# A change to a kernel

A Trainium2 kernel in raw Bass. Each change is traced through the code before it is run; then its result is given, and at the end why.

## The inputs

From the reference program:

~~~python
kernel_name = 'mk_decoder_postln_d1_seqx_r4_e05b19'
~~~

The reference program's inputs, by name, type and shape:

~~~text
x: float32 [16, 256, 256]
ctx_1024: float32 [16, 256, 256]
L0_attn_w_attn: float32 [256, 288]
L0_attn_w_proj: float32 [256, 256]
L0_xattn_Wq: float32 [256, 256]
L0_xattn_Wkv: float32 [256, 512]
L0_xattn_Wproj: float32 [256, 256]
L0_xattn_q_gamma: float32 [16]
L0_xattn_k_gamma: float32 [16]
L0_ffn_weights: float32 [256, 256]
L0_ffn_scale: float32 [256]
L0_ffn_bias: float32 [256]
~~~

## The kernel

This version passes the check below. Parts that the changes do not touch are left out, as marked.

~~~python
import concourse.bass as bass
import concourse.mybir as mybir
from contextlib import ExitStack
F32 = mybir.dt.float32
BF16 = mybir.dt.bfloat16
ALU = mybir.AluOpType
ACT = mybir.ActivationFunctionType
AX = mybir.AxisListType
P = 128
B, T, D = 16, 256, 256
H = 16
HD = D // H
TT = T // P
DC = D // P
HC = H // DC
PARTS = 3
SLOTS = 6
Q_SLOTS = ((0, 3, 5), (1, 4), (2,))
K_SLOTS = ((0, 1, 2), (3, 4), (5,))
K_PART1, K_PART2 = 3 * HD, 5 * HD
QK_ROWS = SLOTS * HD
ROWS = QK_ROWS + 2
SCALE = HD ** -0.5
# ... lines 24 to 36 left out
qS kvS vT maxS:0 maxS:1 maxS:2 maxS:3 maxS:4 maxS:5 maxS:6 maxS:7 maxS:8 maxS:9 maxS:10 maxS:11 mS qkS:0 qkS:1 qkS:2 qkS:3 qkS:4 qkS:5 pvS:0 qkS:6 qkS:7 qkS:8 qkS:9 qkS:10 qkS:11 pvS:1 t1S:0 t1S:1 t2S t3S x1T q qX kv:0 kv:1 kX maxX:0 maxX:1 maxX:2 maxX:3 maxX:4 maxX:5 maxX:6 maxX:7 maxX:8 maxX:9 maxX:10 maxX:11 maxX:12 maxX:13 maxX:14 maxX:15 mX qkX:0 qkX:1 qkX:2 qkX:3 qkX:4 qkX:5 qkX:6 qkX:7 pvX:0 qkX:8 qkX:9 qkX:10 qkX:11 qkX:12 qkX:13 qkX:14 qkX:15 pvX:1 t1X:0 t1X:1 t2X t3X x2T ffn
""",
    "ACT": """
qS kvT kHigh qMid kMid vS mS expS:0 expS:1 expS:2 expS:3 expS:4 expS:5 otS:0 expS:6 expS:7 expS:8 expS:9 expS:10 expS:11 otS:1 t2S x1T q qSq qX qXMid kv:0 kv:1 kSq kX kXMid mX expX:0 expX:1 expX:2 expX:3 expX:4 expX:5 expX:6 expX:7 otX:0 expX:8 expX:9 expX:10 expX:11 expX:12 expX:13 expX:14 expX:15 otX:1 t2X x2T
""",
    "DVE": """
setGamma setFfn qRest kRest qLow kLow maxS:0 maxS:1 maxS:2 maxS:3 maxS:4 maxS:5 maxS:6 maxS:7 maxS:8 maxS:9 maxS:10 maxS:11 mS t1S:0 t1S:1 sum1 stats1 aggr1 ln1 qSum qN qXRest qXLow kSum kN kXRest kXLow maxX:0 maxX:1 maxX:2 maxX:3 maxX:4 maxX:5 maxX:6 maxX:7 maxX:8 maxX:9 maxX:10 maxX:11 maxX:12 maxX:13 maxX:14 maxX:15 mX t1X:0 t1X:1 sum2 stats2 aggr2 ln2 fBias fClip fSum stats3 aggr3 ln3
# ... lines 44 to 50 left out
BANKED = ("qS", "kvS", "vT", "maxS", "mS", "t1S", "t2S", "t3S", "kv", "kX", "x1T", "q", "qX",
# ... lines 52 to 63 left out
def bank_turns():
    uses, count = {}, {}
    for step, k, b in program_of("PE"):
        if step in BANKED:
            banks = RINGS[RING_OF.get(step, "ring")]
            n = count.get(banks, 0)
            count[banks] = n + 1
            uses[(step, k, b)] = (banks[n % len(banks)], n // len(banks))
    return uses
# ... lines 73 to 86 stand in the diff
    "f_bias": 1, "f_clip": 1, "f_sum": 1,
}
PAIRED = {"xT_in": 16, "stored": 16}
def decoder_program(nc, xT_d, x_d, ctxT_d, w_q, w_kv, w_proj, wq, wkv, wproj, q_gamma, k_gamma, ffn_wT, ffn_scale,
                    ffn_bias, out):
    es = ExitStack()
    with es:
        def sb(name, shape, dt=F32):
            return es.enter_context(nc.sbuf_tensor(name, shape, dt))
# ... lines 96 to 100 left out
        identb = sb("identb", [P, P], BF16)
        causal = sb("causal", [P, 4, P], BF16)
        halfpow = sb("halfpow", [P, TT * H])
        waq = sb("waq", [P, DC, D])
        wakv = sb("wakv", [P, DC, P])
        wp = sb("wp", [P, DC, D])
        wqx = sb("wqx", [P, DC, D])
        wkvx = sb("wkvx", [P, DC, 2 * D])
        wpx = sb("wpx", [P, DC, D])
# ... lines 110 to 118 stand in the diff
        xT = [sb(f"xT{j}", [P, DC, T]) for j in range(2)]
        ctxT = sb("ctxT", [P, DC, T])
        x_res = sb("x_res", [P, TT, D])
        x1 = [sb(f"x1_{j}", [P, TT, D]) for j in range(2)]
        x2 = sb("x2", [P, TT, D])
        x3 = [sb(f"x3_{j}", [P, TT, D]) for j in range(2)]
        sum1 = sb("sum1", [P, TT, D])
        sum2 = sb("sum2", [P, TT, D])
        f2 = sb("f2", [P, TT, D])
        f3 = sb("f3", [P, TT, D])
        sum3 = sb("sum3", [P, TT, D])
        stats = {n: sb(f"stats{n}", [P, TT, 6]) for n in (1, 2, 3)}
        mv = {n: sb(f"mv{n}", [P, TT, 2]) for n in (1, 2, 3)}
        ve = {n: sb(f"ve{n}", [P, TT]) for n in (1, 2, 3)}
        rstd = {n: sb(f"rstd{n}", [P, TT]) for n in (1, 2, 3)}
        x1T = sb("x1T", [P, DC, T])
        x2T = sb("x2T", [P, DC, T])
        restS = sb("restS", [P, DC, T])
        partS = [sb(f"partS{j}", [P, PARTS, DC, T], BF16) for j in range(2)]
        kvT = sb("kvT", [P, T])
# ... lines 139 to 145 stand in the diff
        ms = {n: sb(n + "_msq", [P, TT * H]) for n in "kq"}
        rs = {n: sb(n + "_rsq", [P, TT * H]) for n in "kq"}
        normed = {n: sb(n + "_normed", [P, TT, D]) for n in "kq"}
        restX = {n: sb(n + "_rest", [P, DC, T]) for n in "kq"}
        partX = {n: [sb(f"{n}_parts{j}", [P, PARTS, DC, T], BF16) for j in range(2)] for n in "kq"}
        qaS = sb("qaS", [ROWS, H, T], BF16)
        kaS = sb("kaS", [ROWS, T], BF16)
        qaX = sb("qaX", [ROWS, H, T], BF16)
        kaX = sb("kaX", [ROWS, H, T], BF16)
        peak = {n: sb("peak" + n, [P, P]) for n in "SX"}
        neg = {n: sb("neg" + n, [TT * H, 2, P], BF16) for n in "SX"}
        ptS0 = sb("ptS0", [P, H, T])
        ptS1 = sb("ptS1", [P, H, P])
        ptX = sb("ptX", [P, TT, H, T])
        vaS = sb("vaS", [P, TT, 2 * HD])
        vaX = sb("vaX", [P, TT, H, 2 * HD])
        ot = {n: sb("ot" + n, [P, 4, T]) for n in "SX"}
        rden = {n: sb("rden" + n, [P, TT, H]) for n in "SX"}
        on = {n: sb("on" + n, [P, TT, D]) for n in "SX"}
# ... lines 165 to 170 left out
        drained = [sem(f"work{j}_drained") for j in range(n_banks)]
        signal = {name: sem(name) for name in SIGNALS}
# ... lines 173 to 175 left out
        gammas_in = sem("gammas_in")
        proj_in = sem("proj_in")
        late_in = sem("late_in")
        ones_set = sem("ones_set")
        const_set = sem("const_set")
# ... lines 181 to 183 left out
        def done(b, name, k=None):
            return b * SIGNALS[name] + (SIGNALS[name] if k is None else k)
# ... lines 186 to 204 left out
        def _(sp):
            sp.dma_start(xT[0][:, :, :], xT_d[0:D, :].rearrange("(c p) t -> p c t", p=P))\
                .then_inc(paired["xT_in"][0], 16)
            sp.dma_start(wakv[:, :, :], w_kv.rearrange("(c p) n -> p c n", p=P)).then_inc(wa_in, 16)
            sp.dma_start(waq[:, :, :], w_q.rearrange("(c p) n -> p c n", p=P)).then_inc(wa_in, 16)
            sp.dma_start(ctxT[:, :, :], ctxT_d[0:D, :].rearrange("(c p) t -> p c t", p=P))\
                .then_inc(signal["cT_in"], 16)
            sp.dma_start(wkvx[:, :, :], wkv.rearrange("(c p) n -> p c n", p=P)).then_inc(wkv_in, 16)
            def load_weights(b, k):
                if b:
# ... lines 215 to 224 stand in the diff
                    for dst, src in ((wpx, wproj), (wf, ffn_wT)):
                        sp.dma_start(dst[:, :, :], src.rearrange("(c p) n -> p c n", p=P)).then_inc(late_in, 16)
                    for dst, src in ((fscale, ffn_scale), (fbias, ffn_bias)):
                        sp.dma_start(dst[:, :], src.partition_broadcast(P)).then_inc(late_in, 16)
            def load_x(b, k):
                if b == 0:
                    return
                if b >= 2:
                    w = Use("qS", 0, b - 2)
                    sp.wait_ge(w.filled, w.n + 1)
                    w = Use("kvS", 0, b - 2)
                    sp.wait_ge(w.filled, w.n + 1)
                sp.dma_start(xT[b % 2][:, :, :], xT_d[b * D:(b + 1) * D, :].rearrange("(c p) t -> p c t", p=P))\
                    .then_inc(paired["xT_in"][b % 2], 16)
            def load_ctx(b, k):
                if b == 0:
                    return
                w = Use("kv", 0, b - 1)
                sp.wait_ge(w.filled, w.n + 1)
                w = Use("kv", 1, b - 1)
                sp.wait_ge(w.filled, w.n + 1)
                sp.dma_start(ctxT[:, :, :], ctxT_d[b * D:(b + 1) * D, :].rearrange("(c p) t -> p c t", p=P))\
                    .then_inc(signal["cT_in"], 16)
            def load_res(b, k):
                if b >= 1:
                    w = Use("t3S", 0, b - 1)
                    sp.wait_ge(w.drained, w.n + 1)
                sp.dma_start(x_res[:, :, :], x_d[b * T:(b + 1) * T, :].rearrange("(t p) d -> p t d", p=P))\
                    .then_inc(signal["x_res"], 16)
            def stacking(tag, parts, slots, dst, scores):
                def emit(b, part):
                    if b >= 1:
                        sp.wait_ge(signal[scores], done(b - 1, scores))
# ... lines 258 to 267 stand in the diff
                    if b >= 1:
                        sp.wait_ge(signal["scores" + tag], done(b - 1, "scores" + tag))
                    w = Use("m" + tag, 0, b)
                    sp.wait_ge(w.drained, w.n + 1)
                    for part in range(2):
                        row = dst[QK_ROWS + part:QK_ROWS + part + 1, :, :]
                        sp.dma_start(row.rearrange("o h (t q) -> o (h t) q", t=TT), neg[tag][:, part, :])\
                            .then_inc(signal[f"max{tag}_stacked"], 16)
                return emit
            def store(b, k):
                sp.wait_ge(signal["x3"], done(b, "x3"))
                sp.dma_start(out[b * T:(b + 1) * T, :].rearrange("(t p) d -> p t d", p=P), x3[b % 2][:, :, :])\
                    .then_inc(paired["stored"][b % 2], 16)
            run("SP", {"weights": load_weights, "loadX": load_x, "loadC": load_ctx, "loadR": load_res,
                       "qSstack": stacking("qS", partS, Q_SLOTS, qaS, "scoresS"),
                       "kXstack": stacking("kX", partX["k"], K_SLOTS, kaX, "scoresX"),
                       "qXstack": stacking("qX", partX["q"], Q_SLOTS, qaX, "scoresX"), "mS": max_rows("S", qaS),
                       "mX": max_rows("X", qaX), "store": store})
            for j in range(2):
                sp.wait_ge(paired["stored"][j], 16 * (B // 2))
        @block.tensor
        def _(pe):
            def transpose_tokens(step, b, src):
# ... lines 291 to 293 left out
                for c in range(DC):
                    for t in range(TT):
                        mm = pe.transpose(w[:, c * T + t * P:c * T + (t + 1) * P], src[:, t, c * P:(c + 1) * P], ident[:, :])
# ... lines 297 to 314 left out
                        mm = pe.matmul(w[:, m * T:(m + 1) * T], waq[:, c, m * P:(m + 1) * P], xT[b % 2][:, c, :],
                                       start=(c == 0), stop=(c == DC - 1))
                mm.then_inc(w.filled, 1)
            def kvS(b, k):
                pe.wait_ge(paired["xT_in"][b % 2], 16 * (b // 2 + 1))
                w = Use("kvS", 0, b)
                if w.n:
                    pe.wait_ge(w.drained, w.n)
                for c in range(DC):
# ... lines 324 to 329 stand in the diff
                if w.n:
                    pe.wait_ge(w.drained, w.n)
                for t in range(TT):
                    mm = pe.transpose(w[:, t * P:(t + 1) * P], kvT[:, t * P:(t + 1) * P], ident[:, :])
# ... lines 334 to 339 stand in the diff
                if w.n:
                    pe.wait_ge(w.drained, w.n)
                if u < 8:
                    for j in range(2):
                        pe.matmul(w[:, j * T:(j + 1) * T], qaS[0:QK_ROWS, 2 * u + j, P:T], kaS[0:QK_ROWS, :],
                                  start=(j == 0), stop=False, skip_group_check=True)
                    mm = pe.matmul(w[:, :].rearrange("p (h k) -> p h k", h=2)[:, :, P:T], identb[:, :],
                                   causal[:, 0:2, :], start=False, stop=True, skip_group_check=True)
                else:
                    for j in range(4):
                        pe.matmul(w[:, j * P:(j + 1) * P], qaS[0:QK_ROWS, 4 * (u - 8) + j, 0:P], kaS[0:QK_ROWS, 0:P],
# ... lines 351 to 354 left out
            def maxX_(b, u):
                if u == 0:
                    pe.wait_ge(signal["qX_stacked"], done(b, "qX_stacked"))
                    pe.wait_ge(signal["kX_stacked"], done(b, "kX_stacked"))
# ... lines 359 to 362 left out
                for j in range(2):
                    mm = pe.matmul(w[:, j * T:(j + 1) * T], qaX[0:QK_ROWS, h + j, t * P:(t + 1) * P],
                                   kaX[0:QK_ROWS, h + j, :], start=True, stop=True)
                mm.then_inc(w.filled, 1)
            def turn_max(tag, units):
                def emit(b, k):
                    last = Use("max" + tag, units - 1, b)
                    pe.wait_ge(last.drained, last.n + 1)
                    w = Use("m" + tag, 0, b)
                    if w.n:
                        pe.wait_ge(w.drained, w.n)
                    pe.transpose(w[:, 0:P], peak[tag][:, :], ident[:, :]).then_inc(w.filled, 1)
# ... lines 375 to 380 stand in the diff
                n, j = c // 2, c % 2
                if n % 3 < 2:
                    h = 8 * (n // 3) + 4 * (n % 3) + 2 * j
                    pe.matmul(s[:, :], kaS[:, 0:P], qaS[:, h:h + 2, :], start=True, stop=True)\
                        .then_inc(signal["scoresS"], 1)
                else:
                    h = 8 * (n // 3) + 4 * j
                    pe.matmul(s[:, :], kaS[:, P:T], qaS[:, h:h + 4, P:T], start=True, stop=True)\
# ... lines 389 to 394 stand in the diff
                kt, h = c // 2 % 2, 4 * (c // 4) + 2 * (c % 2)
                for j in range(2):
                    mm = pe.matmul(s[:, j * T:(j + 1) * T], kaX[:, h + j, kt * P:(kt + 1) * P], qaX[:, h + j, :],
                                   start=True, stop=True)
                mm.then_inc(signal["scoresX"], 1)
            def score_free(b, tag, c):
                n = score_turn[(tag, c, b)]
                if n >= NSCORE:
                    before, c0, b0 = score_order[n - NSCORE]
# ... lines 404 to 421 left out
            def pvX(b, half):
# ... lines 423 to 425 left out
                out_free(b, "X", half)
                out_bank = out_of(b, "X", half)
                for n in range(4):
                    g, kt = 2 * half + n // 2, n % 2
                    for j in range(4):
                        h = 4 * g + j
                        mm = pe.matmul(out_bank[32 * j:32 * (j + 1), (g % 2) * T:(g % 2 + 1) * T], vaX[:, kt, h, :],
# ... lines 433 to 458 left out
                    if b == 0:
                        pe.wait_ge(loaded, n_loaded)
                    source = Use("t2" + tag, 0, b)
                    pe.wait_ge(source.drained, source.n + 1)
                    project_tokens("t3" + tag, 0, b, onT[tag], weights, {0: 0, 1: D})
                return step
            def kv(b, t):
                if b == 0:
                    pe.wait_ge(wkv_in, 16)
# ... lines 468 to 473 stand in the diff
                pe.wait_ge(signal["x1"], done(b, "x1"))
                transpose_tokens("x1T", b, x1[b % 2])
            def q_(b, k):
                if b == 0:
                    pe.wait_ge(proj_in, 32)
                source = Use("x1T", 0, b)
                pe.wait_ge(source.drained, source.n + 1)
                project_tokens("q", 0, b, x1T, wqx, {0: 0, 1: D})
            def qX(b, k):
                pe.wait_ge(signal["q_norm"], done(b, "q_norm"))
                transpose_tokens("qX", b, normed["q"])
            def x2T_(b, k):
                pe.wait_ge(signal["x2"], done(b, "x2"))
                transpose_tokens("x2T", b, x2)
            def ffn(b, k):
                if b == 0:
                    pe.wait_ge(ffn_set, 1)
# ... lines 491 to 498 stand in the diff
                       "qkS": qkS, "qkX": qkX, "pvS": pvS, "pvX": pvX, "t1S": t1("S"), "t1X": t1("X"),
                       "t2S": t2("S"), "t2X": t2("X"), "t3S": t3("S", wp, proj_in, 32), "t3X": t3("X", wpx, late_in, 64), "kv": kv,
                       "kX": kX, "x1T": x1T_, "q": q_, "qX": qX, "x2T": x2T_, "ffn": ffn})
        @block.scalar
        def _(act):
            def flat(tile):
                return tile[:, :, :].rearrange("p c t -> p (c t)")
            def copy_out(step, dst, product):
                def emit(b, k):
                    if b >= 1:
                        before = Use(product, 0, b - 1)
                        act.wait_ge(before.filled, before.n + 1)
                    w = Use(step, 0, b)
                    act.wait_ge(w.filled, w.n + 1)
                    act.activation(flat(dst), w[:, :], ACT.Copy).then_inc(w.drained, 1)
                return emit
            def kv(b, t):
                if b >= 1:
                    act.wait_ge(signal["k_norm"], done(b - 1, "k_norm"))
                    act.wait_ge(signal["k_sq"], done(b - 1, "k_sq"))
# ... lines 519 to 525 stand in the diff
                    act.wait_ge(signal["q_sq"], done(b - 1, "q_sq"))
                w = Use("q", 0, b)
                act.wait_ge(w.filled, w.n + 1)
                act.activation(flat(qraw), w[:, :], ACT.Copy).then_inc(w.drained, 1)
            def qS(b, k):
                w = Use("qS", 0, b)
                act.wait_ge(w.filled, w.n + 1)
                if b >= 2:
                    act.wait_ge(signal["qS_stacked"], done(b - 2, "qS_stacked"))
                act.activation(partS[b % 2][:, 0, :, :], w[:, :].rearrange("p (c t) -> p c t", c=DC), ACT.Copy)\
                    .then_inc(signal["qS_high"], 1)
            def qMid(b, k):
                source = Use("qS", 0, b)
                act.wait_ge(source.drained, source.n + 1)
                act.activation(partS[b % 2][:, 1, :, :], restS[:, :, :], ACT.Copy).then_inc(signal["qS_mid"], 1)
            def kvT_(b, k):
# ... lines 542 to 547 left out
                act.activation(kvT[:, :], w[:, 0:T], ACT.Copy).then_inc(w.drained, 1)
            def kHigh(b, k):
                source = Use("kvS", 0, b)
                act.wait_ge(source.drained, source.n + 1)
                if b >= 1:
                    act.wait_ge(signal["kS_rest"], done(b - 1, "kS_rest"))
                act.activation(highK[:, :], kvT[0:QK_ROWS, :], ACT.Copy).then_inc(signal["kS_high"], 1)
            def kMid(b, k):
                act.wait_ge(signal["kS_rest"], done(b, "kS_rest"))
                if b >= 1:
                    act.wait_ge(signal["kS_low"], done(b - 1, "kS_low"))
                act.activation(midK[:, :], restK[:, :], ACT.Copy).then_inc(signal["kS_mid"], 1)
            def vS(b, k):
# ... lines 561 to 567 stand in the diff
                               ACT.Copy).then_inc(w.drained, 1)
            def neg_high(tag):
                def emit(b, k):
                    w = Use("m" + tag, 0, b)
                    act.wait_ge(w.filled, w.n + 1)
                    if b >= 1:
                        act.wait_ge(signal[f"max{tag}_stacked"], done(b - 1, f"max{tag}_stacked"))
                    act.activation(neg[tag][:, 0, :], w[0:TT * H, 0:P], ACT.Copy, scale=-1.0)\
                        .then_inc(signal[f"max{tag}_high"], 1)
                return emit
            def expS(b, c):
# ... lines 579 to 582 left out
                if n % 3 < 2:
                    h = 8 * (n // 3) + 4 * (n % 3) + 2 * j
                    dst = ptS0[:, h:h + 2, :]
                else:
                    h = 8 * (n // 3) + 4 * j
                    dst = ptS1[:, h:h + 4, :]
                act.activation(dst.rearrange("p h q -> p (h q)"), score_of(b, "S", c)[:, :], ACT.Exp, scale=SCALE)\
                    .then_inc(signal["expS"], 1)
            def expX(b, c):
# ... lines 592 to 595 left out
                act.activation(ptX[:, kt, h:h + 2, :].rearrange("p h q -> p (h q)"), score_of(b, "X", c)[:, :],
                               ACT.Exp, scale=SCALE).then_inc(signal["expX"], 1)
            def otev(tag):
                def emit(b, half):
# ... lines 600 to 604 left out
                    act.activation(ot[tag][:, 2 * half:2 * half + 2, :].rearrange("p g t -> p (g t)"), out_of(b, tag, half)[:, :],
                                   ACT.Copy).then_inc(signal["ot" + tag], 1)
                return emit
            def square(n, src, step, parts):
                def emit(b, k):
                    for t in range(parts):
                        source = Use(step, t, b)
                        act.wait_ge(source.drained, source.n + 1)
                    if b >= 1:
                        act.wait_ge(signal[n + "_ss"], done(b - 1, n + "_ss"))
                    act.activation(squares[n][:, :, :], src, ACT.Square).then_inc(signal[n + "_sq"], 1)
                return emit
            def kX(b, k):
                w = Use("kX", 0, b)
                act.wait_ge(w.filled, w.n + 1)
                if b >= 2:
# ... lines 621 to 629 stand in the diff
                if b >= 2:
                    act.wait_ge(signal["qX_stacked"], done(b - 2, "qX_stacked"))
                act.activation(partX["q"][b % 2][:, 0, :, :], w[:, :].rearrange("p (c t) -> p c t", c=DC), ACT.Copy)\
# ... lines 633 to 646 stand in the diff
                        "mS": neg_high("S"), "mX": neg_high("X"), "expS": expS, "expX": expX,
                        "otS": otev("S"), "otX": otev("X")})
        @block.vector
        def _(dve):
            dve.memset(peak["S"][:, :], 0.0).then_inc(ones_set, 1)
# ... lines 652 to 664 stand in the diff
                    return
                dve.wait_ge(late_in, 64)
                dve.tensor_scalar(wf_ge[:, :, :], wf[:, :, :], 0.0, 2.0, ALU.is_ge, ALU.mult).then_inc(sign_set, 1)
                dve.wait_ge(sign_set, 1)
                dve.scalar_tensor_tensor(wfT[:, :, :], wf_ge[:, :, :], -1.0,
                                         fscale[:, :].unsqueeze(1).to_broadcast([P, DC, D]), ALU.add, ALU.mult)\
                    .then_inc(ffn_set, 1)
            def qRest(b, k):
                w = Use("qS", 0, b)
# ... lines 674 to 677 left out
                dve.tensor_tensor(restS[:, :, :], w[:, :].rearrange("p (c t) -> p c t", c=DC), partS[b % 2][:, 0, :, :],
                                  ALU.subtract).then_inc(w.drained, 1)
            def qLow(b, k):
                dve.wait_ge(signal["qS_mid"], done(b, "qS_mid"))
                dve.tensor_tensor(partS[b % 2][:, 2, :, :], restS[:, :, :], partS[b % 2][:, 1, :, :], ALU.subtract)\
                    .then_inc(signal["qS_low"], 1)
            def kRest(b, k):
# ... lines 685 to 687 left out
                dve.scalar_tensor_tensor(restK[:, :], highK[:, :], kdrop[:, 0:1], kvT[0:QK_ROWS, :], ALU.mult, ALU.add)\
                    .then_inc(signal["kS_rest"], 1)
            def kLow(b, k):
# ... lines 691 to 693 left out
                dve.scalar_tensor_tensor(kaS[0:QK_ROWS, :], midK[:, :], kdrop[:, 1:2], restK[:, :], ALU.mult, ALU.add)\
                    .then_inc(signal["kS_low"], 1)
            def maxS_(b, u):
# ... lines 697 to 701 left out
                top = peak["S"][:, 0:TT * H].rearrange("p (h t) -> p t h", t=TT)
                if u < 8:
                    dve.tensor_reduce(top[:, 1, 2 * u:2 * u + 2], w[:, :].rearrange("p (h k) -> p h k", h=2),
                                      AX.X, ALU.max).then_inc(w.drained, 1)
                else:
                    dve.tensor_reduce(top[:, 0, 4 * (u - 8):4 * (u - 8) + 4],
                                      w[:, :].rearrange("p (h k) -> p h k", h=4), AX.X, ALU.max).then_inc(w.drained, 1)
            def maxX_(b, u):
# ... lines 710 to 714 left out
                top = peak["X"][:, 0:TT * H].rearrange("p (h t) -> p t h", t=TT)
                t, h = u // 8, 2 * (u % 8)
                dve.tensor_reduce(top[:, t, h:h + 2], w[:, :].rearrange("p (h k) -> p h k", h=2), AX.X,
                                  ALU.max).then_inc(w.drained, 1)
            def neg_low(tag):
                def emit(b, k):
# ... lines 721 to 723 left out
                    if b >= 1:
                        dve.wait_ge(signal[f"max{tag}_stacked"], done(b - 1, f"max{tag}_stacked"))
                    dve.scalar_tensor_tensor(neg[tag][:, 1, :], w[0:TT * H, 0:P], -1.0, neg[tag][:, 0, :], ALU.mult,
                                             ALU.subtract).then_inc(w.drained, 1)
                return emit
            def normalise(tag):
                def emit(b, t):
# ... lines 731 to 735 left out
                    o = w[:, :].rearrange("p (h e) -> p h e", e=2 * HD)
                    dve.reciprocal(rden[tag][:, t, :], o[:, :, HD]).then_inc(signal["rden" + tag], 1)
                    dve.wait_ge(signal["rden" + tag], done(b, "rden" + tag, t + 1))
                    dve.tensor_tensor(on[tag][:, t, :].rearrange("p (h d) -> p h d", d=HD), o[:, :, 0:HD],
                                      rden[tag][:, t, :].unsqueeze(2).to_broadcast([P, H, HD]), ALU.mult)\
# ... lines 741 to 758 left out
            def fBias(b, k):
# ... lines 760 to 763 left out
                dve.tensor_tensor(f2[:, :, :], w[:, :].rearrange("p (t d) -> p t d", t=TT),
                                  fbias[:, :].unsqueeze(1).to_broadcast([P, TT, D]), ALU.add).then_inc(w.drained, 1)
# ... lines 766 to 776 left out
            def stats_of(n, src, b):
                if b >= 1:
                    dve.wait_ge(signal[f"ln{n}_aggr"], done(b - 1, f"ln{n}_aggr"))
                for t in range(TT):
                    dve.bn_stats(stats[n][:, t, :], src[:, t, :]).then_inc(signal[f"ln{n}_stats"], 1)
# ... lines 782 to 801 left out
            def apply_norm(b, n, src, dst):
                dve.wait_ge(signal[f"ln{n}_rstd"], done(b, f"ln{n}_rstd"))
                for t in range(TT):
                    dve.tensor_scalar(dst[:, t, :], src[:, t, :], mv[n][:, t, 0:1], rstd[n][:, t:t + 1],
                                      ALU.subtract, ALU.mult).then_inc(signal[f"x{n}"], 1)
# ... lines 807 to 816 left out
                    dve.wait_ge(last.filled, last.n + 1)
                    dve.wait_ge(signal["f_sum"], done(b - 1, "f_sum"))
                apply_norm(b, 2, sum2, x2)
            def ln3(b, k):
                if b >= 2:
                    dve.wait_ge(paired["stored"][b % 2], 16 * (b // 2))
                apply_norm(b, 3, sum3, x3[b % 2])
            def sum_squares(n):
                def emit(b, k):
# ... lines 826 to 832 stand in the diff
                def emit(b, k):
                    dve.wait_ge(signal[n + "_rs"], done(b, n + "_rs"))
# ... lines 835 to 844 stand in the diff
                dve.wait_ge(w.filled, w.n + 1)
# ... lines 846 to 855 stand in the diff
                dve.wait_ge(signal["qX_high"], done(b, "qX_high"))
                if b >= 1:
                    dve.wait_ge(signal["qX_low"], done(b - 1, "qX_low"))
                dve.tensor_tensor(restX["q"][:, :, :], w[:, :].rearrange("p (c t) -> p c t", c=DC),
                                  partX["q"][b % 2][:, 0, :, :], ALU.subtract).then_inc(w.drained, 1)
            def low(n):
                def emit(b, k):
                    dve.wait_ge(signal[n + "X_mid"], done(b, n + "X_mid"))
                    dve.tensor_tensor(partX[n][b % 2][:, 2, :, :], restX[n][:, :, :], partX[n][b % 2][:, 1, :, :], ALU.subtract)\
                        .then_inc(signal[n + "X_low"], 1)
                return emit
            run("DVE", {"qRest": qRest, "qLow": qLow, "kRest": kRest, "kLow": kLow, "maxS": maxS_, "maxX": maxX_,
# ... lines 868 to 874 stand in the diff
                        "setGamma": set_gamma, "setFfn": set_ffn})
        @block.gpsimd
        def _(pool):
            pool.memset(ident[:, :], 0.0).then_inc(const_set, 1)
            pool.wait_ge(const_set, 1)
            pool.affine_select(out=ident[:, :], in_=ident[:, :], compare_op=ALU.not_equal, fill=1.0, base=0,
                               pattern=[[-1, P]], channel_multiplier=1).then_inc(const_set, 1)
            pool.wait_ge(const_set, 2)
            pool.tensor_copy(identb[:, :], ident[:, :]).then_inc(const_set, 1)
            pool.memset(causal[:, :, :], 0.0).then_inc(const_set, 1)
            pool.wait_ge(const_set, 4)
            pool.affine_select(out=causal[:, :, :], in_=causal[:, :, :], compare_op=ALU.is_ge, fill=MASKED, base=0,
                               pattern=[[0, 4], [-1, P]], channel_multiplier=1).then_inc(const_set, 1)
            pool.memset(kdrop[:, :], -1.0).then_inc(const_set, 1)
            pool.wait_ge(const_set, 6)
            for j, first in enumerate((K_PART1, K_PART2)):
                pool.affine_select(out=kdrop[:, j:j + 1], in_=kdrop[:, j:j + 1], compare_op=ALU.is_ge, fill=0.0,
# ... lines 892 to 897 stand in the diff
                    g = 2 * (n // 3) + n % 3
                    pt, heads = ptS0[:, 4 * g:4 * g + 4, 0:P], 4
                else:
                    pt, heads = ptS1[:, 8 * (n // 3):8 * (n // 3) + 8, :], 8
                pool.affine_select(out=pt, in_=pt, compare_op=ALU.is_ge, fill=0.0, base=0,
                                   pattern=[[0, heads], [1, P]], channel_multiplier=-1).then_inc(signal["maskedS"], 1)
            def inverse_root(n):
                def emit(b, k):
                    pool.wait_ge(signal[n + "_ss"], done(b, n + "_ss"))
                    if b >= 1:
                        pool.wait_ge(signal[n + "_rs"], done(b - 1, n + "_rs"))
                    pool.tensor_scalar(ms[n][:, :], ss[n][:, :], 1.0 / HD, RMS_EPS, ALU.mult, ALU.add)\
                        .then_inc(signal[n + "_ms"], 1)
                    if b >= 1:
                        pool.wait_ge(signal[n + "_norm"], done(b - 1, n + "_norm"))
                    pool.wait_ge(signal[n + "_ms"], done(b, n + "_ms"))
                    pool.tensor_tensor(rs[n][:, :], ms[n][:, :], halfpow[:, :], ALU.pow).then_inc(signal[n + "_rs"], 1)
                return emit
# ... lines 916 to 926 stand in the diff
                    pool.wait_ge(signal[f"ln{n}_aggr"], done(b, f"ln{n}_aggr"))
                    if b >= 1:
                        pool.wait_ge(signal[f"ln{n}_rstd"], done(b - 1, f"ln{n}_rstd"))
                    pool.tensor_scalar(ve[n][:, :], mv[n][:, :, 1], LN_EPS, None, ALU.add)\
                        .then_inc(signal[f"ln{n}_var"], 1)
                    if b >= 1:
                        pool.wait_ge(signal["x%d" % n], done(b - 1, "x%d" % n))
                    pool.wait_ge(signal[f"ln{n}_var"], done(b, f"ln{n}_var"))
                    pool.tensor_tensor(rstd[n][:, :], ve[n][:, :], halfpow[:, 0:TT], ALU.pow)\
# ... lines 936 to 939 left out
_IN = ["xT", "x", "ctxT", "w_q", "w_kv", "w_proj", "wq", "wkv", "wproj", "q_gamma", "k_gamma", "ffn_wT", "ffn_scale",
       "ffn_bias"]
def build(nc):
    shapes = {"xT": [B * D, T], "x": [B * T, D], "ctxT": [B * D, T], "w_q": [D, D], "w_kv": [D, P], "w_proj": [D, D],
              "wq": [D, D], "wkv": [D, 2 * D], "wproj": [D, D], "q_gamma": [HD], "k_gamma": [HD], "ffn_wT": [D, D],
              "ffn_scale": [D], "ffn_bias": [D]}
    ins = [nc.dram_tensor("in_" + n, shapes[n], F32, kind="ExternalInput").ap() for n in _IN]
    out = nc.dram_tensor("out", [B * T, D], F32, kind="ExternalOutput").ap()
    decoder_program(nc, *ins, out)
def kernel(**inputs):
    import numpy as np
    import concourse.bacc as bacc
    from concourse.bass_utils import run_bass_kernel_spmd
    nc = bacc.Bacc("TRN2", target_bir_lowering=False, num_devices=1)
    build(nc)
# ... lines 955 to 967 stand in the diff
    arrays = {"in_" + n: np.ascontiguousarray(v) for n, v in laid.items()}
    r = run_bass_kernel_spmd(nc, [arrays], core_ids=[0])
    return r.results[0]["out"].reshape(B, T, D)
~~~

## The check

Each version is built for the chip and then run in the instruction-level simulator with its race detector on. The run must end, and the outputs must be finite and agree with the reference within bounds. A version can fail by a data race, a semaphore race, a deadlock, NaN or inf, wrong values, a read of memory that it has not written, or a refusal by the build. The simulator fills memory that was never written with NaN and refuses most reads of bytes that still belong to an earlier tile. The race detector takes semaphore waits and drains, with what follows from them, as order. Queue order serves between TensorE's matmuls and transposes, except in the row-tile case below; on another engine it does not order a compute instruction's write after an earlier compute instruction's read, whatever the distance. It also counts as data races, when nothing orders them, two engines on one PSUM bank and 32-partition quadrant, reads included; two matmuls from different row tiles of one tiling mode into one bank and quadrant; and two Pool instructions in which different Q7 cores both read or both write the same 16 partitions, the cores being counted from each operand's start partition. A wait on an engine's compute instruction covers its earlier compute instructions. Most reads of SBUF or PSUM bytes last written under another tensor's name are refused, padding included.

## Change 1, to the kernel above

~~~diff
--- before.py
+++ after.py
@@ -73,14 +73,14 @@
 SIGNALS = {
     "x_res": 16, "cT_in": 16,
     "qS_high": 1, "qS_mid": 1, "qS_low": 1, "kS_high": 1, "kS_mid": 1, "kS_rest": 1, "kS_low": 1,
-    "qS_stacked": 16 * SLOTS * DC, "qX_stacked": 16 * SLOTS * DC, "kX_stacked": 16 * SLOTS * DC,
+    "qS_stacked": 16 * SLOTS, "qX_stacked": 16 * SLOTS, "kX_stacked": 16 * SLOTS,
     "maxS_high": 1, "maxX_high": 1, "maxS_stacked": 32, "maxX_stacked": 32,
     "scoresS": SELF_CHUNKS, "expS": SELF_CHUNKS, "maskedS": 6, "pvS": 2, "otS": 2,
     "scoresX": CROSS_CHUNKS, "expX": CROSS_CHUNKS, "pvX": 2, "otX": 2,
     "rdenS": 2, "rdenX": 2,
     "k_sq": 1, "k_ss": 1, "k_ms": 1, "k_rs": 1, "k_norm": 1, "v_placed": 2,
     "q_sq": 1, "q_ss": 1, "q_ms": 1, "q_rs": 1, "q_norm": 1,
-    "kX_high": DC, "kX_rest": DC - 1, "kX_mid": 1, "kX_low": 1, "qX_high": 1, "qX_mid": 1, "qX_low": 1,
+    "kX_high": 1, "kX_mid": 1, "kX_low": 1, "qX_high": 1, "qX_mid": 1, "qX_low": 1,
     "ln1_stats": 2, "ln1_aggr": 2, "ln1_var": 1, "ln1_rstd": 1, "x1": 2,
     "ln2_stats": 2, "ln2_aggr": 2, "ln2_var": 1, "ln2_rstd": 1, "x2": 2,
     "ln3_stats": 2, "ln3_aggr": 2, "ln3_var": 1, "ln3_rstd": 1, "x3": 2,
@@ -110,9 +110,9 @@
         wf = sb("wf", [P, DC, D])
         wf_ge = sb("wf_ge", [P, DC, D])
         wfT = sb("wfT", [P, DC, D])
-        qg = sb("qg", [P, DC])
-        kg = sb("kg", [P, DC])
-        gamma = sb("gamma", [P, DC])
+        qg = sb("qg", [P, 1])
+        kg = sb("kg", [P, 1])
+        gamma = sb("gamma", [P, 1])
         kdrop = sb("kdrop", [QK_ROWS, 2])
         fscale = sb("fscale", [P, D])
         fbias = sb("fbias", [P, D])
@@ -139,7 +139,7 @@
         restK = sb("restK", [QK_ROWS, T])
         highK = sb("highK", [QK_ROWS, T], BF16)
         midK = sb("midK", [QK_ROWS, T], BF16)
-        kvraw = sb("kvraw", [P, TT, 2 * D])
+        kvraw = sb("kvraw", [P, 2, TT, D])
         qraw = sb("qraw", [P, TT, D])
         squares = {"k": sb("k_squares", [P, TT, D]), "q": sb("q_squares", [P, TT, D])}
         ss = {n: sb(n + "_ssum", [P, TT * H]) for n in "kq"}
@@ -215,10 +215,7 @@
                     return
                 if k == 0:
                     for dst, src in ((qg, q_gamma), (kg, k_gamma)):
-                        for c in range(DC):
-                            sp.dma_start(dst[:, c:c + 1],
-                                         src[c * HC:(c + 1) * HC].unsqueeze(1).to_broadcast([HC, H]))\
-                                .then_inc(gammas_in, 16)
+                        sp.dma_start(dst[:, :], src.unsqueeze(1).to_broadcast([HD, HC])).then_inc(gammas_in, 16)
                     for dst, src in ((wp, w_proj), (wqx, wq)):
                         sp.dma_start(dst[:, :, :], src.rearrange("(c p) n -> p c n", p=P)).then_inc(proj_in, 16)
                 else:
@@ -258,10 +255,9 @@
                     ready = tag + ("_high", "_mid", "_low")[part]
                     sp.wait_ge(signal[ready], done(b, ready))
                     for slot in slots[part]:
-                        for c in range(DC):
-                            row = slot * HD + c * HC
-                            sp.dma_start(dst[row:row + HC, :, :], parts[b % 2][:, part, c, :])\
-                                .then_inc(signal[tag + "_stacked"], 16)
+                        sp.dma_start(dst[slot * HD:(slot + 1) * HD, :, :],
+                                     parts[b % 2][:, part, :, :].rearrange("p c t -> p (c t)"))\
+                            .then_inc(signal[tag + "_stacked"], 16)
                 return emit
             def max_rows(tag, dst):
                 def emit(b, k):
@@ -324,6 +320,8 @@
                     mm = pe.matmul(w[:, 0:T], wakv[:, c, :], xT[b % 2][:, c, :], start=(c == 0), stop=(c == DC - 1))
                 mm.then_inc(w.filled, 1)
             def vT(b, k):
+                if b == 0:
+                    pe.wait_ge(const_set, 7)
                 source = Use("kvS", 0, b)
                 pe.wait_ge(source.drained, source.n + 1)
                 w = Use("vT", 0, b)
@@ -334,6 +332,8 @@
                 mm.then_inc(w.filled, 1)
             def maxS_(b, u):
                 if u == 0:
+                    if b == 0:
+                        pe.wait_ge(const_set, 7)
                     pe.wait_ge(signal["qS_stacked"], done(b, "qS_stacked"))
                     pe.wait_ge(signal["kS_low"], done(b, "kS_low"))
                 w = Use("maxS", u, b)
@@ -375,6 +375,8 @@
                 return emit
             def qkS(b, c):
                 if c == 0:
+                    if b == 0:
+                        pe.wait_ge(ones_set, 3)
                     pe.wait_ge(signal["maxS_stacked"], done(b, "maxS_stacked"))
                 score_free(b, "S", c)
                 s = score_of(b, "S", c)
@@ -389,6 +391,8 @@
                         .then_inc(signal["scoresS"], 1)
             def qkX(b, c):
                 if c == 0:
+                    if b == 0:
+                        pe.wait_ge(const_set, 10)
                     pe.wait_ge(signal["maxX_stacked"], done(b, "maxX_stacked"))
                 score_free(b, "X", c)
                 s = score_of(b, "X", c)
@@ -468,6 +472,8 @@
                 pe.wait_ge(signal["cT_in"], done(b, "cT_in"))
                 project_tokens("kv", t, b, ctxT, wkvx, {t: 0})
             def kX(b, k):
+                if b == 0:
+                    pe.wait_ge(const_set, 7)
                 pe.wait_ge(signal["k_norm"], done(b, "k_norm"))
                 transpose_tokens("kX", b, normed["k"])
             def x1T_(b, k):
@@ -491,8 +497,6 @@
                 source = Use("x2T", 0, b)
                 pe.wait_ge(source.drained, source.n + 1)
                 project_tokens("ffn", 0, b, x2T, wfT, {0: 0, 1: D})
-            pe.wait_ge(const_set, 7)
-            pe.wait_ge(ones_set, 6)
             pe.wait_ge(wa_in, 32)
             run("PE", {"qS": qS, "kvS": kvS, "vT": vT, "maxS": maxS_, "maxX": maxX_,
                        "mS": turn_max("S", MAX_S), "mX": turn_max("X", MAX_X),
@@ -519,7 +523,7 @@
                     act.wait_ge(signal["v_placed"], done(b - 1, "v_placed"))
                 w = Use("kv", t, b)
                 act.wait_ge(w.filled, w.n + 1)
-                act.activation(kvraw[:, t, :], w[:, :], ACT.Copy).then_inc(w.drained, 1)
+                act.activation(kvraw[:, :, t, :], w[:, :].rearrange("p (n d) -> p n d", n=2), ACT.Copy).then_inc(w.drained, 1)
             def q_(b, k):
                 if b >= 1:
                     act.wait_ge(signal["q_norm"], done(b - 1, "q_norm"))
@@ -561,7 +565,7 @@
                 if b >= 1:
                     act.wait_ge(signal["pvS"], done(b - 1, "pvS"))
                 else:
-                    act.wait_ge(ones_set, 6)
+                    act.wait_ge(ones_set, 4)
                 w = Use("vT", 0, b)
                 act.wait_ge(w.filled, w.n + 1)
                 act.activation(vaS[:, :, 0:HD], w[:, 0:TT * P].rearrange("p (t e) -> p t e", t=TT)[:, :, QK_ROWS:QK_ROWS + HD],
@@ -621,9 +625,8 @@
                     act.wait_ge(signal["kX_stacked"], done(b - 2, "kX_stacked"))
                 if b == 0:
                     act.wait_ge(gamma_set, 1)
-                for c in range(DC):
-                    act.activation(partX["k"][b % 2][:, 0, c, :], w[:, c * T:(c + 1) * T], ACT.Copy, scale=gamma[:, c:c + 1])\
-                        .then_inc(signal["kX_high"], 1)
+                act.activation(partX["k"][b % 2][:, 0, :, :], w[:, :].rearrange("p (c t) -> p c t", c=DC), ACT.Copy,
+                               scale=gamma[:, :]).then_inc(signal["kX_high"], 1)
             def qX(b, k):
                 w = Use("qX", 0, b)
                 act.wait_ge(w.filled, w.n + 1)
@@ -633,14 +636,12 @@
                     .then_inc(signal["qX_high"], 1)
             def mid(n):
                 def emit(b, k):
-                    if n == "k":
-                        act.wait_ge(signal["kX_rest"], done(b, "kX_rest"))
                     source = Use(n + "X", 0, b)
                     act.wait_ge(source.drained, source.n + 1)
                     act.activation(partX[n][b % 2][:, 1, :, :], restX[n][:, :, :], ACT.Copy).then_inc(signal[n + "X_mid"], 1)
                 return emit
             run("ACT", {"qS": qS, "qMid": qMid, "kvT": kvT_, "kHigh": kHigh, "kMid": kMid, "vS": vS,
-                        "kv": kv, "kSq": square("k", kvraw[:, :, 0:D], "kv", TT), "kX": kX, "kXMid": mid("k"),
+                        "kv": kv, "kSq": square("k", kvraw[:, 0, :, :], "kv", TT), "kX": kX, "kXMid": mid("k"),
                         "x1T": copy_out("x1T", x1T, "q"), "q": q_, "qSq": square("q", qraw[:, :, :], "q", 1),
                         "qX": qX, "qXMid": mid("q"), "x2T": copy_out("x2T", x2T, "ffn"),
                         "t2S": copy_out("t2S", onT["S"], "t3S"), "t2X": copy_out("t2X", onT["X"], "t3X"),
@@ -652,13 +653,11 @@
             dve.memset(peak["X"][:, :], 0.0).then_inc(ones_set, 1)
             dve.memset(kaS[QK_ROWS:ROWS, :], 1.0).then_inc(ones_set, 1)
             dve.memset(vaS[:, :, :], 1.0).then_inc(ones_set, 1)
-            dve.memset(kaX[QK_ROWS:ROWS, :, :].rearrange("p h t -> p (h t)"), 1.0).then_inc(ones_set, 1)
-            dve.memset(vaX[:, :, :, :].rearrange("p t h d -> p (t h d)"), 1.0).then_inc(ones_set, 1)
             dve.wait_ge(const_set, 9)
             def set_gamma(b, k):
                 if b:
                     return
-                dve.wait_ge(gammas_in, 64)
+                dve.wait_ge(gammas_in, 32)
                 dve.tensor_tensor(gamma[:, :], qg[:, :], kg[:, :], ALU.mult).then_inc(gamma_set, 1)
             def set_ffn(b, k):
                 if b:
@@ -826,7 +825,7 @@
                     dve.wait_ge(signal[n + "_sq"], done(b, n + "_sq"))
                     if b >= 1:
                         dve.wait_ge(signal[n + "_ms"], done(b - 1, n + "_ms"))
-                    dve.tensor_reduce(ss[n][:, :], squares[n][:, :, :].rearrange("p t (h d) -> p (t h) d", d=HD), AX.X,
+                    dve.tensor_reduce(ss[n][:, :].rearrange("p (a h) -> p a h", h=HC), squares[n][:, :, :].rearrange("p t (c d h) -> p (t c) h d", c=DC, d=HD), AX.X,
                                       ALU.add).then_inc(signal[n + "_ss"], 1)
                 return emit
             def rms(n, src, step):
@@ -835,10 +834,10 @@
                     if b >= 1:
                         last = Use(step, 0, b - 1)
                         dve.wait_ge(last.filled, last.n + 1)
-                    dve.tensor_tensor(normed[n][:, :, :].rearrange("p t (d h) -> p t h d", d=HD),
-                                      src.rearrange("p t (h d) -> p t h d", d=HD),
-                                      rs[n][:, :].rearrange("p (t h) -> p t h", t=TT).unsqueeze(3)
-                                      .to_broadcast([P, TT, H, HD]), ALU.mult).then_inc(signal[n + "_norm"], 1)
+                    dve.tensor_tensor(normed[n][:, :, :].rearrange("p t (c d h) -> p (t c) d h", c=DC, d=HD),
+                                      src.rearrange("p t (c d h) -> p (t c) d h", c=DC, d=HD),
+                                      rs[n][:, :].rearrange("p (a h) -> p a h", h=HC).unsqueeze(2)
+                                      .to_broadcast([P, TT * DC, HD, HC]), ALU.mult).then_inc(signal[n + "_norm"], 1)
                 return emit
             def kXRest(b, k):
                 w = Use("kX", 0, b)
@@ -846,10 +845,8 @@
                 dve.wait_ge(signal["kX_high"], done(b, "kX_high"))
                 if b >= 1:
                     dve.wait_ge(signal["kX_low"], done(b - 1, "kX_low"))
-                for c in range(DC):
-                    sent = signal["kX_rest"] if c < DC - 1 else w.drained
-                    dve.scalar_tensor_tensor(restX["k"][:, c, :], w[:, c * T:(c + 1) * T], gamma[:, c:c + 1],
-                                             partX["k"][b % 2][:, 0, c, :], ALU.mult, ALU.subtract).then_inc(sent, 1)
+                dve.scalar_tensor_tensor(restX["k"][:, :, :], w[:, :].rearrange("p (c t) -> p c t", c=DC), gamma[:, :],
+                                         partX["k"][b % 2][:, 0, :, :], ALU.mult, ALU.subtract).then_inc(w.drained, 1)
             def qXRest(b, k):
                 w = Use("qX", 0, b)
                 dve.wait_ge(w.filled, w.n + 1)
@@ -868,7 +865,7 @@
                         "mS": neg_low("S"), "mX": neg_low("X"), "t1S": normalise("S"), "t1X": normalise("X"),
                         "sum1": sum1_, "sum2": sum2_, "ln1": ln1, "ln2": ln2, "ln3": ln3,
                         "kSum": sum_squares("k"), "qSum": sum_squares("q"),
-                        "kN": rms("k", kvraw[:, :, 0:D], "kX"), "qN": rms("q", qraw[:, :, :], "qX"),
+                        "kN": rms("k", kvraw[:, 0, :, :], "kX"), "qN": rms("q", qraw[:, :, :], "qX"),
                         "kXRest": kXRest, "qXRest": qXRest, "kXLow": low("k"), "qXLow": low("q"),
                         "fBias": fBias, "fClip": fClip, "fSum": fSum, "stats1": stats1, "aggr1": aggr(1),
                         "stats2": stats2, "aggr2": aggr(2), "stats3": stats3, "aggr3": aggr(3),
@@ -892,6 +889,10 @@
                                    base=-first, pattern=[[0, 1]], channel_multiplier=1).then_inc(const_set, 1)
             pool.memset(halfpow[:, :], -0.5).then_inc(const_set, 1)
             pool.wait_ge(const_set, 9)
+            pool.memset(kaX[QK_ROWS:ROWS, :, :].rearrange("p h t -> p (h t)"), 1.0).then_inc(const_set, 1)
+            pool.wait_ge(const_set, 10)
+            pool.memset(vaX[:, :, :, :].rearrange("p t h d -> p (t h d)"), 1.0).then_inc(const_set, 1)
+            pool.wait_ge(const_set, 11)
             def mask(b, n):
                 pool.wait_ge(signal["expS"], done(b, "expS", 2 * n + 2))
                 if n % 3 < 2:
@@ -916,11 +917,9 @@
             def place_v(b, t):
                 if b >= 1:
                     pool.wait_ge(signal["pvX"], done(b - 1, "pvX"))
-                else:
-                    pool.wait_ge(ones_set, 6)
                 source = Use("kv", t, b)
                 pool.wait_ge(source.drained, source.n + 1)
-                pool.tensor_copy(vaX[:, t, :, 0:HD], kvraw[:, t, D:2 * D].rearrange("p (h d) -> p h d", d=HD))\
+                pool.tensor_copy(vaX[:, t, :, 0:HD], kvraw[:, 1, t, :].rearrange("p (h d) -> p h d", d=HD))\
                     .then_inc(signal["v_placed"], 1)
             def rstd_of(n):
                 def emit(b, k):
@@ -955,13 +954,17 @@
     a = {n: np.asarray(v) for n, v in inputs.items()}
     x, ctx, w_attn = a["x"], a["ctx_1024"], a["L0_attn_w_attn"]
     w_k, w_v = w_attn[:, D:D + HD], w_attn[:, D + HD:]
+    wkv = a["L0_xattn_Wkv"]
+    def halves(w):
+        return w.reshape(D, HC, DC, HD).transpose(0, 2, 3, 1).reshape(D, D)
     laid = {
         "xT": x.transpose(0, 2, 1).reshape(B * D, T),
         "x": x.reshape(B * T, D),
         "ctxT": ctx.transpose(0, 2, 1).reshape(B * D, T),
-        "w_q": w_attn[:, :D].reshape(D, H, HD).transpose(0, 2, 1).reshape(D, D),
+        "w_q": halves(w_attn[:, :D]),
         "w_kv": np.concatenate([w_k] * SLOTS + [w_v] * 2, axis=1),
-        "w_proj": a["L0_attn_w_proj"], "wq": a["L0_xattn_Wq"], "wkv": a["L0_xattn_Wkv"],
+        "w_proj": a["L0_attn_w_proj"], "wq": halves(a["L0_xattn_Wq"]),
+        "wkv": np.concatenate([halves(wkv[:, :D]), wkv[:, D:]], axis=1),
         "wproj": a["L0_xattn_Wproj"], "q_gamma": a["L0_xattn_q_gamma"], "k_gamma": a["L0_xattn_k_gamma"],
         "ffn_wT": a["L0_ffn_weights"].T, "ffn_scale": a["L0_ffn_scale"], "ffn_bias": a["L0_ffn_bias"],
     }
~~~

### Trace

**Step 1. Hunks in diff order.**
- SIGNALS: the three `_stacked` totals go from 192 to 96; `kX_high` becomes 1; `kX_rest` is gone.
- `qg`, `kg`, `gamma`: [P,2] becomes [P,1].
- `kvraw`: [P,TT,2D] becomes [P,2,TT,D].
- Gamma loads: two DMAs instead of four.
- `stacking`: one DMA per slot, 16 destination rows, 512-element source rows.
- PE: `const_set` 7 moves into `vT`, `maxS_`, `kX`; `ones_set` 3 into `qkS`; `const_set` 10 into `qkX`. The opening waits on `const_set` 7 and `ones_set` 6 go.
- ACT `kv` evacuation, `vS` wait (6 to 4), `kX` (one activation), `mid`, the `kSq` source.
- DVE: two memsets leave; `gammas_in` 32; `sum_squares`, `rms`, `kXRest` get new views.
- Pool: memsets of the `kaX` rows and `vaX`, `const_set` 10 and 11; `place_v` loses its wait.
- Host: `halves` permutes w_q, Wq and the K half of Wkv.

**Step 2. Does the host permutation match the stacking?**
`w.reshape(D, HC, DC, HD).transpose(0, 2, 3, 1)` with HC=8, DC=2, HD=16 puts head h = 2*hc + c, element d, at column c*128 + d*8 + hc. After projection, chunk c holds partition d*8 + hc. The stack source `"p c t -> p (c t)"` gives, for partition d*8+hc, offset c*256+t. The destination rows `slot*HD:(slot+1)*HD` flatten to d, then h*256+t. In stream order the source lands at hc*512 + c*256 + t = (2hc+c)*256 + t. First: p=0 fills heads 0 and 1 of d=0. Middle: p=67 is d=8, hc=3, heads 6 and 7. Last: p=127 is d=15, hc=7, heads 14 and 15. Both sides hold 65536 elements. The mapping is exact.

**Step 3. Is that DMA legal?**
The source keeps partitions in dim 0 with 512 contiguous elements beneath; the destination has 16 partitions in dim 0 and h, t inside the row. Neither side steps partitions in a later dim, which is the mis-addressing the Trainium skill warns about in "DMA: Bandwidth & Descriptors". Unequal shapes of equal element count already occur in the old form, [8,16,256] against [128,256]. The innermost lengths now differ as well, 256 against 512, unless dims merge; here both sides are contiguous within their partitions. The gamma load had unequal last dims too (16 repeated against 1). Some builder risk remains, with no printed line refusing it.

**Step 4. Stacked counts.**
`Q_SLOTS` has 3+2+1 = 6 entries, `K_SLOTS` the same. 6*16 = 96 = `16 * SLOTS`. For b=0 PE waits 96, for b=1 192, for b=15 1536. Counts agree, for the b-2 reuse waits as well.

**Step 5. Gamma.**
`src.unsqueeze(1).to_broadcast([HD, HC])` delivers gamma[d] to partition d*8+hc, identical in both chunks, so one column suffices. Two DMAs give 32, and DVE waits 32. ACT waits `gamma_set` before `scale=gamma[:, :]`; DVE's `kXRest` waits `kX_high`, which follows from it.

**Step 6. RMS normalisation.**
`squares` viewed `"p t (c d h) -> p (t c) h d"`: t step 256, c step 128 count 2, so (t c) merges to step 128 count 4. Input is [P,4,8,16] and output [P,4,8] on `ss`, index t*16 + c*8 + hc, 32 values. In `rms`, `rs` becomes [P,4,1,8] broadcast to [P,4,16,8], against `(t c) d h`. The same (t,c,hc) index is used in both. Three free dims per operand, as the earlier `p t h d` form had. `kvraw[:, 0, :, :]` now has t step 256, so its merge is valid too; under the old [P,TT,2D] layout it would not have been. `normed` columns stay c*128 + d*8 + hc, which `transpose_tokens` turns into the layout of step 2.

**Step 7. kvraw.**
Output `kvraw[:, :, t, :]` is [P,2,256]; the input view is [P,2,256] of one 512-column bank. K lands in plane 0, V in plane 1. V columns of wkv are not permuted, and `place_v` reads `(h d)`. Reuse waits (`k_norm`, `k_sq`, `v_placed` of b-1) still cover every reader. `kSq` waits both `kv` drains.

**Step 8. kX split without kX_rest.**
ACT writes both chunks in one instruction, `kX_high` = b+1. DVE waits it, reads the bank once and increments `w.drained` once. `mid` waits `source.drained`, now covering all of `restX["k"]`. ACT and DVE never hold the bank together. No printed line still names `kX_rest`.

**Step 9. Constants after the PE opening waits are removed.**
Pool counts: ident 1, 2; identb 3; causal memset 4, select 5; kdrop 6; two selects 7, 8; halfpow 9; kaX 10; vaX 11. `qS` and `kvS` use no ident. `vT` waits 7 before the first transpose, hence also before the causal read in `maxS_`.
DVE counts: peakS 1, peakX 2, kaS 3, vaS 4. `qkS` waits 3 before reading the kaS ones rows. `vS` waits 4 before writing vaS. All targets are reachable.

**Step 10. Does the lost `ones_set` 6 leave peak's memset unordered with the reduces?**
The memset of `peak["S"]` and the `maxS` reduce are both DVE writes. PE `maxS:0` waits `kS_low`, incremented by a DVE compute instruction after the memsets; a wait on an engine's compute instruction covers its earlier compute instructions. The reduce is held by PE's fill. The peakX memset lies before that same increment, so its reduces are ordered as well. PE's transpose reads peak after `last.drained`.

**Step 11. New Pool memsets.**
The kaX memset starts at partition 96, so Q7 core 0 serves 96-97, while in halfpow and vaX core 6 serves them. That would be a cross-core conflict, but `pool.wait_ge(const_set, 9)` stands before and `pool.wait_ge(const_set, 10)` after. The vaX memset to `place_v` copy is ordered by `pool.wait_ge(const_set, 11)`. Both are SBUF, legal for Pool. The kaX rows 96-97 are disjoint from the stacking rows 0-95; `qkX` waits 10. The lines opening `pvX` are left out; the vaX ones precede `v_placed` on Pool, so any order giving it V gives it the ones.

**Step 12. Forecast.**
No fault was found. Riskiest new access: Pool's partition-96 memset of `kaX`, closed by the waits on 9 and 10 and by `qkX`'s wait on 10. Residual risk lies in the [16,16,256] against [128,512] DMA and in omitted lines. The version should pass.

Verdict before the run: it passes the check (chance of passing: 88 in 100).

### Result

The version passed the check.

## Why change 1 passed

A near version failed with a data race:

~~~text
RaceCondition: Serialization hazard (Pool instruction with Q7 core 6 writing SBUF partitions 96-111 then Pool instruction with Q7 core 0 writing SBUF partitions 96-111): the earlier instruction is Pool instruction #14 and engine Pool is only synchronized with Pool instructions through #11 when the current instruction issues; two Q7 cores both reading, or both writing, the same 16 SBUF partitions at the same time can corrupt data and hang the Pool engine (seen on trn2 hardware). Make the Pool engine wait for the earlier instruction's completion before it issues the current one.
Earlier instruction:
[cut]
~~~

From that version to this one:

~~~diff
--- before.py
+++ after.py
@@ -889,7 +889,9 @@
                                    base=-first, pattern=[[0, 1]], channel_multiplier=1).then_inc(const_set, 1)
             pool.memset(halfpow[:, :], -0.5).then_inc(const_set, 1)
+            pool.wait_ge(const_set, 9)
             pool.memset(kaX[QK_ROWS:ROWS, :, :].rearrange("p h t -> p (h t)"), 1.0).then_inc(const_set, 1)
+            pool.wait_ge(const_set, 10)
             pool.memset(vaX[:, :, :, :].rearrange("p t h d -> p (t h d)"), 1.0).then_inc(const_set, 1)
-            pool.wait_ge(const_set, 9)
+            pool.wait_ge(const_set, 11)
             def mask(b, n):
                 pool.wait_ge(signal["expS"], done(b, "expS", 2 * n + 2))
@@ -916,6 +918,4 @@
                 if b >= 1:
                     pool.wait_ge(signal["pvX"], done(b - 1, "pvX"))
-                else:
-                    pool.wait_ge(const_set, 11)
                 source = Use("kv", t, b)
                 pool.wait_ge(source.drained, source.n + 1)
~~~

The likeliest place to break was Pool's new memset of `kaX[QK_ROWS:ROWS, :, :]`. `QK_ROWS` is 96, and the cores of a Pool compute instruction are counted from the operand's start partition, so core 0 writes partitions 96-97. The memset of `halfpow[:, :]` before it and that of `vaX` after it start at partition 0, so core 6 writes 96-111 there.

The deciding rule, from the check and the message, is that two Q7 cores may not both write the same 16 partitions in Pool instructions that nothing orders. The GPSIMD skill page agrees that consecutive Pool instructions are no barrier between cores. Here `pool.wait_ge(const_set, 9)` before and `pool.wait_ge(const_set, 10)` after the kaX memset order both pairs.

The near version had no wait between the three memsets; its wait on 9 came after them. Its message names core 6 writing, then core 0. That order fits halfpow then kaX (likely; the pair is cut), since kaX then vaX would read core 0, then core 6. The latter pair is unordered there too, but no run shows it reported.

In the kernel before the change, DVE wrote these `kaX` rows, so no Q7 core was involved.

The trace in hindsight. The forecast was right. Step 11 decided it: it counted core 0 from start partition 96, set core 6 of halfpow and vaX against it, and named the waits on 9 and 10 as separators.



Step 10's "The reduce is held by PE's fill" rests on omitted lines of `maxS_` and `maxX_`. Step 11 says openly that the opening of `pvX` is left out. Step 3 found no line refusing the new stacking DMA and left its legality as a doubt; the pass settles that for the build and simulator, not for a chip. The pass also bears out the 96 counts of step 4 and the permutation of step 2.

To carry over. When a memset moves to Pool and its operand starts above partition 0, count the Q7 cores from that start and check for a completion wait between it and each neighbouring Pool write that reaches the same 16 partitions through another core.
